# A change to a kernel

A Trainium2 kernel in raw Bass. Each change is traced through the code before it is run; then its result is given, and at the end why.

## The inputs

From the reference program:

~~~python
kernel_name = 'mk_decoder_preln_d2_seqx_r8_5e5c4a'
~~~

The reference program's inputs, by name, type and shape:

~~~text
x: float32 [4, 256, 256]
ctx_512: float32 [4, 256, 64]
L0_attn_q_w: float32 [2048, 256]
L0_attn_q_b: float32 [2048]
L0_attn_k_w: float32 [2048, 256]
L0_attn_k_b: float32 [2048]
L0_attn_v_w: float32 [2048, 256]
L0_attn_v_b: float32 [2048]
L0_attn_a_w: float32 [16, 256]
L0_attn_a_b: float32 [16]
L0_attn_b_w: float32 [16, 256]
L0_attn_b_b: float32 [16]
L0_attn_og_w: float32 [2048, 256]
L0_attn_o_w: float32 [256, 2048]
L0_attn_o_b: float32 [256]
L0_xattn_W_k: float32 [64, 64]
L0_xattn_b_k: float32 [64]
L0_xattn_ln_gamma: float32 [256]
L0_xattn_ln_beta: float32 [256]
L0_ffn_U: float32 [8, 256, 64]
L0_ffn_V: float32 [8, 64, 256]
L0_ffn_W1: float32 [256, 256]
L0_ffn_b1: float32 [256]
L0_ffn_W2: float32 [256, 8]
L0_ffn_b2: float32 [8]
L1_attn_Wqkv_w: float32 [768, 256]
L1_attn_Wqkv_b: float32 [768]
L1_attn_out_w: float32 [256, 256]
L1_attn_out_b: float32 [256]
L1_xattn_Wq: float32 [2048, 256]
L1_xattn_w_kc_q: float32 [16, 128, 192]
L1_xattn_w_kc_kv: float32 [16, 128, 64]
L1_xattn_W_qr: float32 [16, 192, 64]
L1_xattn_W_kr: float32 [16, 64, 64]
L1_xattn_Wo: float32 [256, 2048]
L1_ffn_w_gate: float32 [256, 8]
L1_ffn_w_gate_up: float32 [8, 256, 256]
L1_ffn_w_down: float32 [8, 128, 256]
L1_ffn_w_sh_gate_up: float32 [256, 1024]
L1_ffn_w_sh_down: float32 [512, 256]
~~~

## The kernel

This version passes the check below. Parts that the changes do not touch are left out, as marked.

~~~python
from contextlib import ExitStack, contextmanager
import concourse.bass as bass
from concourse import mybir
F32 = mybir.dt.float32
F32R = mybir.dt.float32r
ALU = mybir.AluOpType
ACT = mybir.ActivationFunctionType
AX_X = mybir.AxisListType.X
ds = bass.ds
P = 128
B, S, D = 4, 256, 256
T = B * S
NT = T // P
KT = D // P
TB = S // P
LN_EPS = 1e-5
H0, D0, CHUNK = 16, 128, 64
NORM_FLOOR = (1e-12 ** 2) * D0
XC = 64
X0_EPS = 1e-6
X0_SCALE = 256 ** -0.5
FK, FR = 8, 64
FM = FK * FR // P
H1, D1 = 16, 16
# ... lines 25 to 31 stand in the diff
CHUNKS = 2 * HP2
STEPS = 2 * CHUNKS
NQ = 32
BLOCKS = Q2 // NQ
TILES = 2 * Q2 // P
A_AT = 24
WEIGHTS = "GGGGGGGGAAAAAAAAAAAAAAAAMMMM"
E6, I6, SH6 = 8, 128, 512
SF = SH6 // P
UNITS = E6 + SF
WOVEN = [(1, 0), (1, 1), (2, 0), (1, 2), (2, 1), (1, 3), (2, 2), (3, 0), (2, 3), (3, 1), (3, 2), (3, 3)]
def chunk(n):
    if n < 4:
        return n % 2, n // 2
    if n >= CHUNKS - 4:
        return HP2 - 2 + n % 2, (n - CHUNKS + 4) // 2
    return n // 2, n % 2
def step(s):
    p, c = chunk(s // 2)
    return p, 2 * c + s % 2
def first_use(p):
    return min(n for n in range(CHUNKS) if chunk(n)[0] == p)
def last_use(p):
# ... lines 55 to 77 left out
def lay_out(np, g):
# ... lines 79 to 88 left out
    return {
# ... lines 90 to 92 left out
        "o_w": g["L0_attn_o_w"].reshape(D, H0, D0).transpose(2, 1, 0),
# ... lines 94 to 124 left out
def constants(np):
# ... lines 126 to 131 left out
    sin_k, cos_k = tables(S, XC)
    sin_k[:, 0:XC // 2] *= -1
    sin_q, cos_q = [w.T for w in tables(S, Q2)]
# ... lines 135 to 142 left out
    return {
# ... lines 144 to 149 left out
        "ident": np.eye(P, dtype=np.float32),
        "mask": (0.5 * same).astype(np.float32),
    }
def decoder(nc, a, out):
    with ExitStack() as kept:
        def sb(name, shape, dt=F32):
            return kept.enter_context(nc.sbuf_tensor(name, shape, dt))
# ... lines 157 to 161 left out
        X = sb("X", [P, NT, D])
        HN = sb("HN", [P, NT, D])
        HT = sb("HT", [P, KT, T])
        ident = sb("ident", [P, P])
# ... lines 166 to 173 left out
        with ExitStack() as at_end:
            passing(at_end, "big_first_half", [P, 8192])
            down_hi, down_lo = [passing(at_end, n, [P, E6, D], F32R) for n in ("down_hi", "down_lo")]
            act_hi, act_lo = [passing(at_end, n, [P, 3, S], F32R) for n in ("act_hi", "act_lo")]
# ... lines 178 to 185 left out
        work = sb("work", [P, 9216])
# ... lines 187 to 189 left out
        o_w = sb("o_w", [P, H0, D])
# ... lines 191 to 199 left out
        bt = work[:, 7 * T:7 * T + 6 * NT * H0].rearrange("p (n c) -> p n c", n=6)
# ... lines 201 to 203 left out
        qkT = work[:, 0:2 * T].rearrange("p (n t) -> p n t", n=2)
        qk_tok = work[:, 2 * T:3 * T].rearrange("p (t c) -> p t c", t=4)
        attn = work[:, 3 * T:4 * T].rearrange("p (t i) -> p t i", t=NT)
        v_tok = work[:, 4 * T:6 * T].rearrange("p (j t d) -> p j t d", j=2, t=NT)
        gate = work[:, 6 * T:8 * T].rearrange("p (j t d) -> p j t d", j=2, t=NT)
        tanh_g = work[:, 8 * T:8 * T + 256].rearrange("p (n d) -> p n d", n=2)
        qkv_b = work[:, 8 * T + 256:9 * T].rearrange("p (j c) -> p j c", j=2)
        gated = HN[:, 0:NT // 2, :].rearrange("p (t o) d -> p t o d", t=NT // 2).rearrange("p t o (u d) -> p (t o u) d", u=2)
        w_new = HN[:, NT // 2:NT, :].rearrange("p t d -> p (t d)")
        w_first = o_w[:, 0:KT * 4 * D0 // D, :].rearrange("p h d -> p (h d)")
# ... lines 214 to 219 left out
        ctx_tok = work[:, 3 * T:3 * T + NT * XC].rearrange("p (t c) -> p t c", t=NT)
        ctxT = work[0:XC, 2 * T:3 * T]
# ... lines 222 to 226 left out
        cos_k = work[:, 0:2 * XC].rearrange("p (t c) -> p t c", t=TB)
        sin_k = work[:, 2 * XC:4 * XC].rearrange("p (t c) -> p t c", t=TB)
        rot_k = work[:, 4 * XC:4 * XC + NT * XC].rearrange("p (t c) -> p t c", t=NT)
        lat2 = work[:, 5 * T:6 * T].rearrange("p (t c) -> p t c", t=NT)
        lat = sb("lat", [P, NT, XC])
        latT = sb("latT", [P, T])
        x_sim = work[:, 0:1024].rearrange("p (n t j) -> p n t j", n=2, t=TB)
        x_e = work[:, 1024:2048].rearrange("p (n t j) -> p n t j", n=2, t=TB)
        x_oT = work[0:XC, 2048:2560].rearrange("p (n i) -> p n i", n=2)
# ... lines 236 to 246 left out
        f_h = work[:, 2560:3072].rearrange("p (m t) -> p m t", m=KT)
        f_vx = work[:, 3072:4096].rearrange("p (m t) -> p m t", m=FM)
        f_ax = work[:, 4096:5120].rearrange("p (m t) -> p m t", m=FM)
        f_aT = work[0:FK, 5120:5376]
        f_al = sb("f_al", [P, 3, TB, FK])
        f_st = sb("f_st", [P, 3, TB])
        FH = bank[6][:, :].rearrange("p (m t) -> p m t", m=KT)
        FL = bank[6][:, 0:TB * FK].rearrange("p (t k) -> p t k", t=TB)
        FT = bank[6][0:FK, 0:S]
        FA = [b[:, :].rearrange("p (m t) -> p m t", m=2) for b in bank[2:4]]
        FX = FA
        FO = bank[4][:, :].rearrange("p (t d) -> p t d", t=TB)
        wo_T = o_w[:, :, :]
        Mw = o_w[:, 0:H2 // 2, :]
        WP = bank[0:2]
        kc_kv = big[:, 8192:8192 + H2 * XC].rearrange("p (h c) -> p h c", h=H2)
        qr_T = big[:, 9216:9216 + H2 * Q2].rearrange("p (m q) -> p m q", m=HP2)
        kr_T = big[:, 6144:6144 + HP2 * P].rearrange("p (m c) -> p m c", m=HP2)
        wq = big[:, 12288:12288 + H2 * D].rearrange("p (h i) -> p h i", h=H2)
        wkc = work[:, 5376:5376 + H2 * Q2].rearrange("p (h q) -> p h q", h=H2)
        A = big[:, 0:HP2 * KT * 2 * Q2].rearrange("p (m k c) -> p m k c", m=HP2, k=KT)
        a_b = sb("a_b", [P, 6])
        a_bs = sb("a_bs", [P, 6])
# ... lines 270 to 286 stand in the diff
        AB = bank[1][:, :].rearrange("p (m t) -> p m t", m=KT)
        AB_last = bank[2][:, :].rearrange("p (m t) -> p m t", m=KT)
        rope = big[:, 6144:6144 + 6 * S].rearrange("p (n s) -> p n s", n=6)
        l_pr = work[:, 0:3072].rearrange("p (n t) -> p n t", n=6)
        l_rot = work[:, 3072:4608].rearrange("p (o t) -> p o t", o=TILES)
        l_p = work[:, 4608:6656].rearrange("p (n t l) -> p n t l", n=4, t=TB)
        l_pT = work[:, 6656:7680].rearrange("p (j l t) -> p j l t", j=2, l=TB)
        l_cT = big[:, 8192:16384].rearrange("p (m t) -> p m t", m=HP2)
        l_nm = sb("l_nm", [P, 4, TB])
        l_sum = sb("l_sum", [P, 4, TB])
        l_rc = sb("l_rc", [P, 4, TB])
        LQ = bank[0:2]
        LU = bank[2]
        LS = [b[:, :].rearrange("p (t l) -> p t l", t=TB) for b in bank[3:5]]
        LT = [b[:, :].rearrange("p (l t) -> p l t", l=TB) for b in bank[5:7]]
        LC = bank[7][:, :].rearrange("p (n t) -> p n t", n=2)
        LF = [bank[n] for n in (0, 1, 0, 1, 3, 4, 5, 3)]
        LNB = [bank[n] for n in (2, 2, 6, 7)]
        e_gate = sb("e_gate", [P, KT, E6])
        e_rev = sb("e_rev", [P, E6])
        e_gu = big[:, 0:4096].rearrange("p (k e f) -> p k e f", k=KT, e=E6)
        e_sgu = big[:, 4096:6144].rearrange("p (k f) -> p k f", k=KT)
        e_dn = big[:, 6144:8192].rearrange("p (e d) -> p e d", e=E6)
        e_r = work[:, 8704:8704 + 6 * NT * E6].rearrange("p (n t e) -> p n t e", n=6, t=NT)
        e_s = sb("e_s", [P, 6, NT])
        e_comb = sb("e_comb", [P, NT, E6])
        e_th = work[:, 4608:5120].rearrange("p (n t) -> p n t", n=2)
        e_sg = work[:, 5120:5632].rearrange("p (n t) -> p n t", n=2)
        e_act = work[:, 5632:6144].rearrange("p (n t) -> p n t", n=2)
# ... lines 316 to 327 left out
        with ExitStack() as mid:
            f_wvu = passing(mid, "f_wvu", [P, 2048])
            gam_row = passing(mid, "gam_row", [P, S])
            bet_row = passing(mid, "bet_row", [P, S])
# ... lines 332 to 440 left out
        as_nm = sem("as_nm")
        as_exp = sem("as_exp")
        at_mm = sem("at_mm")
        at_ev = sem("at_ev")
        at_od = sem("at_od")
        as_rc = sem("as_rc")
        ap_ok = sem("ap_ok")
# ... lines 448 to 498 left out
        def _(sp):
            for b in range(B):
                sp.dma_start(X[:, TB * b:TB * b + TB, :], xv[:, TB * b:TB * b + TB, :]).then_inc(ld_x[b], 16)
                if b == 0:
                    sp.dma_start(ident[:, :], a["ident"]).then_inc(ld_c, 16)
# ... lines 504 to 517 left out
            sp.dma_start(o_w[:], a["o_w"]).then_inc(ld_o, 16)
# ... lines 519 to 556 left out
        def _(pool):
            nc.gpsimd.memset(half[:, :], -0.5).then_inc(consts, 1)
            pool.wait_ge(consts, 1)
            def ln_power(s, b, place=None):
                at = TB * b if place is None else place
                pool.wait_ge(ln_ve, ln_before(s, b) + 1)
                nc.gpsimd.tensor_tensor(ln_r[:, at:at + TB], ln_var[:, at:at + TB], half[:, 0:TB],
# ... lines 564 to 572 left out
            for b in range(B):
                pool.wait_ge(h_hi, b + 1)
                nc.gpsimd.tensor_tensor(H_lo[:, :, b * S:b * S + S], HT[:, :, b * S:b * S + S],
                                        H_hi[:, :, b * S:b * S + S].bitcast(F32), ALU.subtract).then_inc(h_lo, 1)
            pool.wait_ge(ln_h, B)
            pool.wait_ge(ld_1, 16 * 4)
            nc.gpsimd.tensor_tensor(X[:, :, :], X[:, :, :], ob_row[:, :].unsqueeze(1).broadcast_to([P, NT, D]),
# ... lines 580 to 593 left out
            ln_power(1, 0)
            ln_power(1, 1)
            similarity_power(0)
            ln_power(2, 0)
            similarity_power(1)
            ln_power(1, 2)
            ln_power(2, 1)
            similarity_power(2)
            ln_power(1, 3)
            ln_power(2, 2)
            ln_power(3, 0)
            similarity_power(3)
            ln_power(2, 3)
            ln_power(3, 1)
            ln_power(3, 2)
            ln_power(3, 3)
            pool.wait_ge(fo_read, B)
            nc.gpsimd.memset(work[:, 2560:4672], 0.0).then_inc(consts, 1)
            pool.wait_ge(ln_h, 4 * B)
            pool.wait_ge(ld_4, 16 * 7)
            nc.gpsimd.tensor_tensor(X[:, :, :], X[:, :, :], aob_row[:, :].unsqueeze(1).broadcast_to([P, NT, D]),
                                    ALU.add).then_inc(x_bias, 1)
# ... lines 616 to 623 stand in the diff
                cols = slice(b * S, b * S + S)
                nc.gpsimd.tensor_tensor(x_lo[:, :, cols], HT[:, :, cols], x_hi[:, :, cols].bitcast(F32), ALU.subtract).then_inc(xl_ok, 1)
            def fused_lo(p, k):
                pool.wait_ge(ah_ok, KT * p + k + 1)
                nc.gpsimd.tensor_tensor(A_lo[:, p % 2, k, :], A[:, p, k, :], A_hi[:, p % 2, k, :].bitcast(F32), ALU.subtract).then_inc(al_ok, 1)
            for K in range(ALL):
                b, k = divmod(K, PAIRS)
                if b and k == OUT_AT:
                    ln_power(4, b - 1, 0)
                normalise(K)
                if b > 1 and k == 0:
                    latent_input_lo(b - 2)
                if A_AT < K <= A_AT + 4:
                    fused_lo((K - A_AT - 1) // KT, (K - A_AT - 1) % KT)
            def rotated(n):
                pool.wait_ge(lb_rot, TILES * n + 3)
                if n:
                    pool.wait_ge(lu_mm, n)
                nc.gpsimd.tensor_tensor(l_rot[:, 0:2, :], l_pr[:, 0:2, :], l_pr[:, 2:4, :], ALU.add)
                nc.gpsimd.tensor_tensor(l_rot[:, 2, :], l_pr[:, 4, :], l_pr[:, 5, :], ALU.add).then_inc(lb_add, 1)
            def scaled(s):
                pool.wait_ge(ls_rc, s + 1)
                for j in range(2):
                    n = (2 * s + j) % 4
                    nc.gpsimd.tensor_tensor(l_p[:, n], l_p[:, n], l_rc[:, n, :].unsqueeze(2).broadcast_to([P, TB, S]),
                                            ALU.mult).then_inc(lp_ok, 1)
            def layer_norm_lo(b):
                pool.wait_ge(e_hi, b + 1)
                cols = slice(b * S, b * S + S)
# ... lines 653 to 696 left out
        def _(v):
            link = Chain(v, dve)
            def ln_stats(s, b, place=None):
                at = TB * b if place is None else place
                two = slice(at, at + TB)
                for i in range(TB):
                    ins = nc.vector.bn_stats(ln_stat[:, at + i, :], X[:, ds(TB * b + i, 1), :].rearrange("p o c -> p (o c)"))
# ... lines 704 to 706 left out
                for i in range(TB):
                    ins = nc.vector.bn_aggr(ln_mv[:, at + i, :], ln_stat[:, at + i, :])
                link(ins)
                nc.vector.tensor_scalar(ln_var[:, two], ln_mv[:, two, 1], LN_EPS, None, ALU.add).then_inc(ln_ve, 1)
            def ln_apply(s, b, place=None):
                at = TB * b if place is None else place
                two = slice(at, at + TB)
                v.wait_ge(ln_pw, ln_before(s, b) + 1)
                link(nc.vector.scalar_tensor_tensor(out=ln_t[:, two], in0=ln_r[:, two], scalar=-0.5, in1=ln_r[:, two],
                                                    op0=ALU.mult, op1=ALU.mult))
                link(nc.vector.tensor_tensor(ln_t[:, two], ln_t[:, two], ln_var[:, two], ALU.mult))
                link(nc.vector.scalar_tensor_tensor(out=ln_rstd[:, two], in0=ln_t[:, two], scalar=1.5, in1=ln_r[:, two],
                                                    op0=ALU.add, op1=ALU.mult))
                for i in range(TB):
                    ins = nc.vector.tensor_scalar(HN[:, at + i:at + i + 1, :], X[:, ds(TB * b + i, 1), :],
                                                  ln_mv[:, at + i, 0:1], ln_rstd[:, at + i:at + i + 1],
# ... lines 723 to 732 left out
            nc.vector.tensor_tensor(kv[:, :, :], bank[3][:, :].rearrange("p (t c) -> p t c", t=NT),
                                    bk_row[:, :].unsqueeze(1).broadcast_to([P, NT, XC]), ALU.add).then_inc(kvn_ok, 1)
            hf = XC // 2
            for b in range(B):
                two = slice(TB * b, TB * b + TB)
                nc.vector.tensor_tensor(rot_k[:, two, 0:hf], ctx_tok[:, two, hf:XC], sin_k[:, :, 0:hf], ALU.mult)
                nc.vector.tensor_tensor(rot_k[:, two, hf:XC], ctx_tok[:, two, 0:hf], sin_k[:, :, hf:XC], ALU.mult)
                ins = nc.vector.tensor_tensor(lat[:, two, :], ctx_tok[:, two, :], cos_k, ALU.mult)
# ... lines 741 to 807 left out
            link(nc.vector.tensor_tensor(z.rearrange("p (t h) -> p t h", t=NT), PRB.rearrange("p (t h) -> p t h", t=NT),
                                         bb_row[:, :].unsqueeze(1).broadcast_to([P, NT, H0]), ALU.add))
# ... lines 810 to 834 left out
            def similarity(b):
# ... lines 836 to 862 left out
                nc.vector.tensor_reduce(x_nm[:, n, :], x_sim[:, n], AX_X, ALU.max, negate=True).then_inc(xs_nm, 1)
# ... lines 864 to 872 left out
            def mixture(b):
# ... lines 874 to 876 left out
                link(nc.vector.tensor_tensor(lg, FL, f_b2[:, :].unsqueeze(1).broadcast_to(wide), ALU.add))
                link(nc.vector.tensor_reduce(f_st[:, 0, :], lg, AX_X, ALU.max))
                nc.vector.tensor_tensor(lg, lg, f_st[:, 0, :].unsqueeze(2).broadcast_to(wide), ALU.subtract).then_inc(fl_ex, 1)
                v.wait_ge(fl_e, b + 1)
                link(nc.vector.tensor_reduce(f_st[:, 1, :], ex, AX_X, ALU.add))
                link(nc.vector.reciprocal(f_st[:, 2, :], f_st[:, 1, :]))
                nc.vector.tensor_tensor(al, ex, f_st[:, 2, :].unsqueeze(2).broadcast_to(wide), ALU.mult).then_inc(fl_al, 1)
# ... lines 884 to 937 left out
            ln_rows(2, 3)
            mixture(2)
            add_mixture(1)
            ln_stats(3, 1)
            weigh(2)
            ln_apply(3, 1)
            mixture(3)
            add_mixture(2)
            ln_stats(3, 2)
            weigh(3)
            ln_apply(3, 2)
            add_mixture(3)
            ln_rows(3, 3)
            def value_rows(b):
                v.wait_ge(av_tr, b + 1)
                for n in range(TB * KT):
                    src = bank[1][:, n * P:n * P + P].rearrange("p (g o c) -> p o g c", g=4, o=2)
                    for o in range(2):
                        ins = nc.vector.tensor_copy(a_vd[b % 2][n][:, o], src[:, o])
                ins.then_inc(av_ok, 1)
            def attend_rows(K):
                b, k = divmod(K, PAIRS)
# ... lines 960 to 975 stand in the diff
                if 1 <= b < B and k == OUT_AT + 1:
                    ln_apply(4, b - 1, 0)
            def attend_self(b):
                v.wait_ge(ao_mm, b + 1)
                xb = X[:, ds(TB * b, TB), :]
                src = AB if b < B - 1 else AB_last
# ... lines 982 to 988 stand in the diff
            def rope_wide(n, o):
                i = TILES * n + o
                v.wait_ge(lb_mm, i + 1)
                if o == 0 and n:
                    v.wait_ge(lb_add, n)
                nc.vector.tensor_tensor(l_pr[:, 2 * o:2 * o + 2, :].rearrange("p n (b s) -> p n b s", b=2),
                                        LQ[i % 2][:, :].rearrange("p (b s) -> p b s", b=2).unsqueeze(1).broadcast_to([P, 2, 2, S]),
                                        rope[:, 2 * o:2 * o + 2, :].unsqueeze(2).broadcast_to([P, 2, 2, S]),
                                        ALU.mult).then_inc(lb_rot, 1)
            def rope_mixed(n):
                i = TILES * n + 2
                v.wait_ge(lb_mm, i + 1)
                src = LQ[i % 2][:, :].rearrange("p (b s) -> p b s", b=2)
                out = l_pr[:, 4:6, :].rearrange("p n (b s) -> p n b s", b=2)
                low, high = slice(0, P // 2), slice(P // 2, P)
                nc.vector.tensor_tensor(out[:, 0], src, rope[:, 4, :].unsqueeze(1).broadcast_to([P, 2, S]), ALU.mult)
                for at, to in ((low, high), (high, low)):
                    ins = nc.vector.tensor_tensor(out[to, 1], src[at], rope[at, 5, :].unsqueeze(1).broadcast_to([P // 2, 2, S]),
                                                  ALU.mult)
                ins.then_inc(lb_rot, 1)
            def query_lo(n):
                for j in range(2):
                    at, to = slice(XC * j, XC * j + XC), slice(XC - XC * j, 2 * XC - XC * j)
                    v.wait_ge(lu_hi, 2 * n + j + 1)
                    nc.vector.tensor_tensor(l_u[to, n % 2, j, :], LU[at, :], l_u[at, n % 2, j, :].bitcast(F32),
                                            ALU.subtract).then_inc(lu_ok, 1)
            def row_max(s):
                for j in range(2):
                    v.wait_ge(ls_mm, 2 * s + j + 1)
                    nc.vector.tensor_reduce(l_nm[:, (2 * s + j) % 4, :], LS[j], AX_X, ALU.max, negate=True).then_inc(ls_nm, 1)
            def row_scale(s):
                two = slice(2 * s % 4, 2 * s % 4 + 2)
                v.wait_ge(ls_exp, 2 * s + 2)
                nc.vector.reciprocal(l_rc[:, two, :], l_sum[:, two, :]).then_inc(ls_rc, 1)
# ... lines 1023 to 1062 left out
            def first_best(p, best, one, sc, mi):
                wide = [P, NT, E6]
                link(nc.vector.tensor_reduce(best, p, AX_X, ALU.max))
                link(nc.vector.tensor_tensor(sc, p, best.unsqueeze(2).broadcast_to(wide), ALU.is_equal))
                link(nc.vector.tensor_tensor(sc, sc, e_rev[:, :].unsqueeze(1).broadcast_to(wide), ALU.mult))
                link(nc.vector.tensor_reduce(mi, sc, AX_X, ALU.max))
                link(nc.vector.tensor_tensor(one, sc, mi.unsqueeze(2).broadcast_to(wide), ALU.is_equal))
# ... lines 1070 to 1072 left out
            def route_logits():
                v.wait_ge(er_mm, B)
                link(nc.vector.tensor_reduce(mx, EL, AX_X, ALU.max))
                nc.vector.tensor_tensor(lg, EL, mx.unsqueeze(2).broadcast_to(wide), ALU.subtract).then_inc(er_sub, 1)
            def route_first():
                v.wait_ge(er_exp, 1)
                link(nc.vector.tensor_reduce(sm, ex, AX_X, ALU.add))
                link(nc.vector.reciprocal(rc, sm))
                link(nc.vector.tensor_tensor(p, ex, rc.unsqueeze(2).broadcast_to(wide), ALU.mult))
# ... lines 1082 to 1086 left out
            def route_weights():
# ... lines 1088 to 1092 left out
                link(nc.vector.tensor_tensor(e_comb[:, :, :], p, rc.unsqueeze(2).broadcast_to(wide), ALU.mult))
# ... lines 1094 to 1166 left out
        def _(act):
            def ln_columns(s, b, src):
                act.wait_ge(ln_tr, ln_before(s, b) + 1)
                nc.scalar.copy(HT[:, :, ds(S * b, S)], src[:, :].rearrange("p (k t) -> p k t", k=KT)).then_inc(ln_ht, 1)
            def weights_hi(h, j, after, src=w_new):
# ... lines 1172 to 1174 left out
                nc.scalar.copy(W_hi[:, j].rearrange("p k c -> p (k c)"), src).then_inc(w_hi, 1)
            for b in range(B):
                if b == 1:
                    weights_hi(0, 0, False, w_first)
                if b == 2:
                    act.wait_ge(ld_cx, 16 * 7)
                    for n in range(2):
                        act.wait_ge(kvt_mm, n + 1)
                        nc.scalar.activation(kvT[:, 512 * n:512 * n + 512], bank[n][0:XC, :], ACT.Identity,
                                             bias=bk_col[:, :]).then_inc(kvt_ok, 1)
                ln_columns(0, b, bank[6 + b % 2])
                act.wait_ge(ln_ht, b + 1)
                nc.scalar.copy(H_hi[:, :, b * S:b * S + S], HT[:, :, b * S:b * S + S]).then_inc(h_hi, 1)
            def squares(h, j, t, after):
# ... lines 1189 to 1191 left out
                for n in range(2):
                    ins = nc.scalar.activation(sq_out[:, n, :], qk_tok[:, t % 4, n * D0:n * D0 + D0], ACT.Square,
                                               accum_out=sumsq[:, j, n, t:t + 1])
                ins.then_inc(sq_ok, 1)
            def columns(h, n):
                act.wait_ge(tq_mm, 4 * h + n + 1)
                nc.scalar.copy(qkT[:, :, n * S:n * S + S], TQ).then_inc(tq_ok, 1)
            def head_out(g):
                for n in range(2):
                    act.wait_ge(tr_mm, 2 * g + n + 1)
                    nc.scalar.copy(outT[:, ds(g, 1), 512 * n:512 * n + 512].rearrange("p o t -> p (o t)"),
# ... lines 1203 to 1224 left out
            for n in range(2):
                act.wait_ge(lat_mm, n + 1)
                nc.scalar.copy(latT[:, 512 * n:512 * n + 512], bank[4 + n][:, :]).then_inc(latT_ok, 1)
            z, m, u, w, lw, c = [bt[:, n, :] for n in range(6)]
            act.wait_ge(bt_abs, 1)
            nc.scalar.activation(u, c, ACT.Exp, scale=-1.0).then_inc(bt_exp, 1)
# ... lines 1231 to 1242 left out
            def context_out(b):
                act.wait_ge(xo_mm, b + 1)
                nc.scalar.activation(x_oT[:, b % 2, :], XO[0:XC, 0:S], ACT.Copy, scale=X0_SCALE).then_inc(xo_ok, 1)
            def context_exp(b):
                n = b % 2
                act.wait_ge(xs_nm, b + 1)
                for t in range(TB):
                    ins = nc.scalar.activation(x_e[:, n, t, :], x_sim[:, n, t, :], ACT.Exp, bias=x_nm[:, n, t:t + 1],
                                               accum_out=x_sum[:, n, t:t + 1])
                ins.then_inc(xs_exp, 1)
            def hidden(b):
                act.wait_ge(fh_mm, b + 1)
                for m in range(KT):
                    ins = nc.scalar.activation(f_h[:, m, :], FH[:, m, :], ACT.Relu, bias=f_b1[:, m:m + 1])
                ins.then_inc(fh_ok, 1)
            def ranks(b, n):
                act.wait_ge(fx_mm, 2 * b + n + 1)
                nc.scalar.copy(f_vx[:, 2 * n:2 * n + 2, :], FX[n]).then_inc(fx_ok, 1)
            def mixture_exp(b):
                act.wait_ge(fl_ex, b + 1)
                nc.scalar.activation(f_al[:, 1], f_al[:, 0], ACT.Exp).then_inc(fl_e, 1)
            def mixture_columns(b):
                act.wait_ge(fa_tr, b + 1)
                nc.scalar.copy(f_aT, FT).then_inc(fa_T, 1)
            def keep_fused(i):
                act.wait_ge(wp_mm, i + 1)
                m = WEIGHTS[:i].count(WEIGHTS[i])
                if WEIGHTS[i] == "G":
                    ins = nc.scalar.copy(Gw[:, m], WP[i % 2][:, 0:TILES * P].rearrange("p (o c) -> p o c", o=TILES))
                elif WEIGHTS[i] == "A":
                    ins = nc.scalar.copy(A[:, m // KT, m % KT, :], WP[i % 2][:, 0:2 * Q2])
                else:
                    ins = nc.scalar.copy(Mw[:, 2 * m:2 * m + 2, :], WP[i % 2][:, :].rearrange("p (m d) -> p m d", m=2))
# ... lines 1276 to 1329 left out
            ln_columns(3, 2, turned)
            keep_next(18, 27)
            def next_columns(b, kind):
                act.wait_ge(a_mm, 3 * b + kind + 1)
                if kind == 0:
                    for m in range(KT):
                        ins = nc.scalar.activation(a_q[:, b % 2, m, :], AB[:, m, :], ACT.Identity, bias=a_bs[:, m:m + 1],
                                                   scale=D1 ** -0.5)
                elif kind == 1:
                    for o in range(2):
                        for m in range(KT):
                            ins = nc.scalar.activation(a_k[b % 2][:, o, m, :], AB[:, m, :], ACT.Identity,
                                                       bias=a_bs[:, 2 + 2 * o + m:3 + 2 * o + m], scale=a_par[:, o:o + 1])
                else:
                    for m in range(KT):
                        ins = nc.scalar.activation(a_vT[:, m, :], AB[:, m, :], ACT.Identity, bias=a_b[:, 4 + m:5 + m])
                ins.then_inc(a_ok, 1)
            act.wait_ge(a_bias, 1)
            for kind in range(3):
                next_columns(0, kind)
            ln_columns(3, B - 1, bank[7])
            def context_columns(b, m):
                act.wait_ge(ac_mm, KT * b + m + 1)
# ... lines 1353 to 1372 stand in the diff
                    latent_columns(b - 1, bank[1])
                if A_AT <= K < A_AT + 4:
                    fused_hi((K - A_AT) // KT, (K - A_AT) % KT)
            def latent_columns(b, src):
                act.wait_ge(ln_tr, ln_before(4, b) + 1)
                nc.scalar.copy(x_hi[:, :, S * b:S * b + S], src[:, :].rearrange("p (k t) -> p k t", k=KT)).then_inc(xh_ok, 1)
                nc.scalar.copy(HT[:, :, S * b:S * b + S], src[:, :].rearrange("p (k t) -> p k t", k=KT)).then_inc(ln_ht, 1)
            def fused_hi(p, k):
# ... lines 1381 to 1387 stand in the diff
                act.wait_ge(lu_mm, n + 1)
                for j in range(2):
                    at = slice(XC * j, XC * j + XC)
                    nc.scalar.copy(l_u[at, n % 2, j, :], LU[at, :]).then_inc(lu_hi, 1)
            def step_exps(s):
                for j in range(2):
                    act.wait_ge(ls_nm, 2 * s + j + 1)
                    n = (2 * s + j) % 4
                    for t in range(TB):
                        ins = nc.scalar.activation(l_p[:, n, t, :], LS[j][:, t, :], ACT.Exp, bias=l_nm[:, n, t:t + 1],
                                                   accum_out=l_sum[:, n, t:t + 1])
                    ins.then_inc(ls_exp, 1)
            def turned(s, j):
                act.wait_ge(lt_mm, 2 * s + j + 1)
                nc.scalar.copy(l_pT[:, j], LT[j]).then_inc(lt_ok, 1)
            def attended(s):
                p, b = step(s)
                act.wait_ge(lv_mm, s + 1)
                nc.scalar.copy(l_cT[:, p, b * S:b * S + S], LC[:, s % 2, :]).then_inc(lc_ok, 1)
            def layer_norm_hi(b):
                ln_columns(5, b, LNB[b])
                act.wait_ge(ln_ht, ln_before(5, b) + 1)
                nc.scalar.copy(E_hi[:, :, b * S:b * S + S], HT[:, :, b * S:b * S + S]).then_inc(e_hi, 1)
            def unit_hi(u):
                nc.scalar.copy(unit_part(u, UE_hi, US_hi), unit_weights(u)).then_inc(u_hi, 1)
            nc.scalar.copy(lat_hi[:, :], latT[:, :]).then_inc(lat_r, 1)
            latent_columns(B - 1, bank[3])
            query_hi(0)
            for s in range(STEPS + 2):
# ... lines 1417 to 1430 left out
                if s == 6:
                    act.wait_ge(ld_s, 16)
                    nc.scalar.copy(shared_hi[:, :, :], e_sdn[:, :, :]).then_inc(ds_hi, 1)
# ... lines 1434 to 1443 left out
            def route_exp():
                act.wait_ge(er_sub, 1)
                nc.scalar.activation(e_r[:, 1], e_r[:, 0], ACT.Exp).then_inc(er_exp, 1)
            def down_weights_hi(n):
                nc.scalar.copy(down_hi[:, 4 * n:4 * n + 4], e_dn[:, 4 * n:4 * n + 4]).then_inc(d_hi, 1)
            def gated_hi(U, n, after):
# ... lines 1450 to 1452 left out
                nc.scalar.copy(act_hi[:, n % 3], e_act[:, n % 2]).then_inc(ea_hi, 1)
# ... lines 1454 to 1477 left out
        def _(pe):
            mm = nc.tensor.matmul
            def ln_turn(s, b, dst, place=None, behind=1):
# ... lines 1481 to 1483 left out
                for t in range(TB):
                    for k in range(KT):
                        ins = nc.tensor.transpose(dst[:, k * S + t * P:k * S + t * P + P],
                                                  HN[:, (TB * b if place is None else place) + t, k * P:k * P + P],
                                                  ident[:, :])
# ... lines 1489 to 1502 left out
            def project_tile(h, j, t, after):
# ... lines 1504 to 1509 left out
                cols = slice(t * P, t * P + P)
# ... lines 1511 to 1515 left out
            def turn_queries(h, n, after):
# ... lines 1517 to 1519 left out
                for c in range(2):
                    for t in range(2):
                        ins = nc.tensor.transpose(TQ[:, c, t * P:t * P + P], qk_tok[:, (2 * n + t) % 4, c * D0:c * D0 + D0], ident[:, :])
# ... lines 1523 to 1543 left out
            def turn_head(g, n):
                pe.wait_ge(gated_ok, 2 * g + n + 1)
                for t in range(4 * n, 4 * n + 4):
                    ins = nc.tensor.transpose(OV[n][:, t % 4, :], gated[:, t, :], ident[:, :])
# ... lines 1548 to 1565 left out
            for t in range(NT):
                ins = nc.tensor.transpose(bank[4 + t // 4][:, t % 4 * P:t % 4 * P + P], lat2[:, t, :], ident[:, :])
# ... lines 1568 to 1587 left out
            def context_product(b):
                pe.wait_ge(ln_ht, ln_before(1, b) + 1)
                for k in range(KT):
                    ins = mm(XO[0:XC, 0:S], kv[:, TB * b + k, :], HT[:, k, b * S:b * S + S],
                             start=(k == 0), stop=(k == KT - 1))
                ins.then_inc(xo_mm, 1)
            def context_similarity(b):
# ... lines 1595 to 1597 left out
                for t in range(TB):
                    ins = mm(XS[:, t, :], x_oT[:, b % 2, t * P:t * P + P], kvT[:, b * S:b * S + S],
                             start=True, stop=True)
                ins.then_inc(xs_mm, 1)
            def out_tile(t, part):
                if t >= 2 and part == 0:
                    pe.wait_ge(o_read, t - 1)
                for h in range(H0 // 2 * part, H0 // 2 * part + H0 // 2):
                    ins = mm(bank[t % 2][:, 0:D], outT[:, h, t * P:t * P + P], o_w[:, h, :],
# ... lines 1607 to 1609 left out
            def ffn_hidden(b):
# ... lines 1611 to 1613 left out
                for m in range(KT):
                    for k in range(KT):
                        ins = mm(FH[:, m, :], f_w1[:, k, m * P:m * P + P], HT[:, k, b * S:b * S + S],
                                 start=(k == 0), stop=(k == KT - 1))
                ins.then_inc(fh_mm, 1)
            def ffn_ranks(b, n):
                if b:
                    pe.wait_ge(fa_ok, 2 * b - 1 + n)
                for m in range(2):
                    for k in range(KT):
                        ins = mm(FX[n][:, m, :], f_v[:, k, (2 * n + m) * P:(2 * n + m + 1) * P], HT[:, k, b * S:b * S + S],
# ... lines 1625 to 1632 left out
            def ffn_alpha(b):
                pe.wait_ge(fl_al, b + 1)
                for t in range(TB):
                    ins = nc.tensor.transpose(FT[:, t * P:t * P + P], f_al[:, 2, t, :], ident[:, :])
# ... lines 1637 to 1689 left out
            def project(b, kind):
                if kind:
                    pe.wait_ge(a_ok, 3 * b + kind)
                elif not b:
                    pe.wait_ge(ln_ht, ln_before(3, 0) + 1)
                else:
                    pe.wait_ge(av_ok, b)
                    pe.wait_ge(ln_ht, 4 * B + max(0, b - 2))
                if kind < 3:
                    for m in range(KT):
                        for k in range(KT):
                            ins = mm(AB[:, m, :], a_w[:, k, kind * D + m * P:kind * D + m * P + P], HT[:, k, b * S:b * S + S],
                                     start=(k == 0), stop=(k == KT - 1))
                    ins.then_inc(a_mm, 1)
                else:
                    for t in range(TB):
                        for m in range(KT):
                            ins = nc.tensor.transpose(bank[1][:, t * D + m * P:t * D + m * P + P], a_vT[:, m, t * P:t * P + P], ident[:, :])
                    ins.then_inc(av_tr, 1)
# ... lines 1709 to 1789 left out
            pe.wait_ge(wp_ok, len(WEIGHTS))
            for kind in range(3):
                project(0, kind)
            turn(3, 3)
            def pair_scores(K):
                b, k = divmod(K, PAIRS)
                if k == 0:
                    pe.wait_ge(a_ok, 3 * b + 2)
                if K >= 2:
                    pe.wait_ge(as_exp, 2 * K - 2)
                for t in range(TB):
                    for n in (2 * K, 2 * K + 1):
                        m, o, g = n % H1 // 8, n % 8 // 4, n % 4
                        rows = slice(32 * g, 32 * g + 32)
                        ins = mm(AS[n % 4][:, t, :], a_q[rows, b % 2, m, t * P:t * P + P], a_k[b % 2][rows, o, m, :],
                                 start=True, stop=True)
                        if t == TB - 1:
                            ins.then_inc(as_mm, 1)
            def pair_turn(K):
                for i, n in enumerate((2 * K, 2 * K + 1)):
                    pe.wait_ge(ap_ok, n + 1)
                    if K:
# ... lines 1812 to 1818 stand in the diff
                pe.wait_ge(at_ev, 2 * Q + 2)
                pe.wait_ge(at_od, 2 * Q + 2)
                if k == 0:
                    pe.wait_ge(av_ok, b + 1)
                if k % 2 == 0 and Q:
                    pe.wait_ge(ac_T, Q // 2)
                for l in range(TB):
                    for n in range(4 * Q, 4 * Q + 4):
                        m, o, g = n % H1 // 8, n % 8 // 4, n % 4
                        ins = mm(AC[32 * g:32 * g + 32, m, :], a_v[b % 2][:, l, n % H1, :], a_pT[:, n % 8, l, :],
                                 start=(o == 0 and l == 0), stop=(o == 1 and l == TB - 1))
                if k % 2:
                    ins.then_inc(ac_mm, 1)
            def project_out(b, dst):
                pe.wait_ge(ac_T, KT * b + KT)
                for t in range(TB):
                    for c in range(KT):
                        ins = mm(dst[:, t, :], a_cT[:, c, t * P:t * P + P], a_ow[:, c, :], start=(c == 0), stop=(c == KT - 1))
                ins.then_inc(ao_mm, 1)
            pe.wait_ge(consts, 2)
            project(0, 3)
            def latent_tile(n, o):
                p, c = chunk(n)
                i = TILES * n + o
                if o == 0 and n == first_use(p):
                    pe.wait_ge(al_ok, KT * p + KT)
                if o == 0:
                    pe.wait_ge(xl_ok, 2 * c + 2)
                if i >= 2:
                    pe.wait_ge(lb_rot, i - 1)
                for k in range(KT):
                    for m, (a_part, x_part) in enumerate(((A_hi, x_hi), (A_hi, x_lo), (A_lo, x_hi))):
# ... lines 1851 to 1862 stand in the diff
                    pe.wait_ge(av_ok, min(b + 2, B))
                    project_out(b - 1, AB)
# ... lines 1865 to 1876 stand in the diff
            def latent_query(n):
                pe.wait_ge(lb_add, n + 1)
                if n:
                    pe.wait_ge(lu_ok, 2 * n)
                for o in range(TILES):
                    ins = mm(LU[:, :], Gw[:, chunk(n)[0], o, :], l_rot[:, o, :], start=(o == 0), stop=(o == TILES - 1))
                ins.then_inc(lu_mm, 1)
            def step_scores(s):
                b, n = step(s)[1], s // 2
                at = S * (b % 2)
                pe.wait_ge(lu_ok, 2 * n + 2)
                if s:
                    pe.wait_ge(ls_exp, 2 * s)
                for j in range(2):
                    for t in range(TB):
                        for m, part in enumerate((lat_hi, lat_lo)):
                            ins = mm(LS[j][:, t, :], l_u[:, n % 2, j, at + t * P:at + t * P + P], part[:, b * S:b * S + S],
                                     start=(m == 0), stop=(m == 1))
                    ins.then_inc(ls_mm, 1)
            def step_turn(s, j):
                pe.wait_ge(lp_ok, 2 * s + j + 1)
                if s:
                    pe.wait_ge(lt_ok, 2 * s - 1 + j)
                for l in range(TB):
                    for t in range(TB):
                        ins = nc.tensor.transpose(LT[j][:, l, t * P:t * P + P], l_p[:, (2 * s + j) % 4, t, l * P:l * P + P], ident[:, :])
# ... lines 1903 to 1920 left out
            def expert_up(b, u, after):
# ... lines 1922 to 1928 left out
                for gu in range(2):
                    for k in range(KT):
                        w_hi, w_lo = unit_part(u, UE_hi, US_hi), unit_part(u, UE_lo, US_lo)
                        for m, (w_part, x_part) in enumerate(((w_hi, E_hi), (w_hi, E_lo), (w_lo, E_hi))):
                            ins = mm(EG[u % 2][:, gu, :], w_part[:, k, gu, :], x_part[:, k, ds(b * S, S)],
# ... lines 1934 to 1952 left out
            pe.wait_ge(at_ev, ALL)
# ... lines 1954 to 2024 left out
def kernel(**inputs):
# ... lines 2026 to 2037 left out
    out = nc.dram_tensor("out_x", (B, S, D), F32, kind="ExternalOutput").ap()
    decoder(nc, args, out)
    return run_bass_kernel_spmd(nc, [feeds], core_ids=[0]).results[0]["out_x"]
~~~

## The check

Each version is built for the chip and then run in the instruction-level simulator with its race detector on. The run must end, and the outputs must be finite and agree with the reference within bounds. A version can fail by a data race, a semaphore race, a deadlock, NaN or inf, wrong values, a read of memory that it has not written, or a refusal by the build. The simulator fills memory that was never written with NaN and refuses most reads of bytes that still belong to an earlier tile.

## Change 1, to the kernel above

~~~diff
--- before.py
+++ after.py
@@ -25,7 +25,9 @@
 HM = P // D1
 PAIRS = H1 // 2
 ALL = PAIRS * B
-OUT_AT = 4
+OUT_AT = 5
+BEHIND = 3
+RING = 8
 LN_AT = 7
 H2, K2, Q2, R2 = 16, 128, 192, 64
 HP2 = H2 // 2
@@ -270,17 +272,18 @@
         a_par = sb("a_par", [P, 2])
         aob_row = sb("aob_row", [P, D])
         a_q = work[:, 0:1024].rearrange("p (j m t) -> p j m t", j=2, m=KT)
-        a_k = [work[:, at:at + 1024].rearrange("p (o m t) -> p o m t", o=2, m=KT) for at in (1024, 7744)]
+        a_k = [work[:, 1024:2048].rearrange("p (o m t) -> p o m t", o=2, m=KT),
+               o_w[:, H0 // 2:H0 // 2 + 4, :].rearrange("p (o m) t -> p o m t", o=2)]
         a_vT = work[:, 2048:2560].rearrange("p (m t) -> p m t", m=KT)
         a_v = [work[:, at:at + 1024].rearrange("p (l n c) -> p l n c", l=TB, n=H1) for at in (2560, 3616)]
         a_vd = [[work[:, at + n * 256:at + n * 256 + 288].rearrange("p (o c) -> p o c", o=2)[:, :, 0:P]
                  .rearrange("p o (g c) -> p o g c", g=4)[:, :, :, 0:D1] for n in range(TB * KT)] for at in (2560, 3616)]
-        a_p = work[:, 4672:7744].rearrange("p (n t s) -> p n t s", n=6, t=TB)
+        a_p = work[:, 4672:4672 + RING * TB * S].rearrange("p (n t s) -> p n t s", n=RING, t=TB)
         a_cT = HN[:, TB:2 * TB, :]
         a_pT = big[:, 8192:12288].rearrange("p (n l t) -> p n l t", n=8, l=TB)
-        a_nm = sb("a_nm", [P, 6, TB])
-        a_sum = sb("a_sum", [P, 6, TB])
-        a_rc = sb("a_rc", [P, 6, TB])
+        a_nm = sb("a_nm", [P, RING, TB])
+        a_sum = sb("a_sum", [P, RING, TB])
+        a_rc = sb("a_rc", [P, RING, TB])
         AS = [b[:, :].rearrange("p (t s) -> p t s", t=TB) for b in (bank[2], bank[3], bank[0], bank[6])]
         AT = [b[:, :].rearrange("p (l t) -> p l t", l=TB) for b in bank[4:6]]
         AC = bank[7][:, :].rearrange("p (m t) -> p m t", m=KT)
@@ -616,8 +619,8 @@
             def normalise(K):
                 pool.wait_ge(as_rc, K + 1)
                 for n in (2 * K, 2 * K + 1):
-                    nc.gpsimd.tensor_tensor(a_p[:, n % 6], a_p[:, n % 6],
-                                            a_rc[:, n % 6, :].unsqueeze(2).broadcast_to([P, TB, S]), ALU.mult).then_inc(ap_ok, 1)
+                    nc.gpsimd.tensor_tensor(a_p[:, n % RING], a_p[:, n % RING],
+                                            a_rc[:, n % RING, :].unsqueeze(2).broadcast_to([P, TB, S]), ALU.mult).then_inc(ap_ok, 1)
             def latent_input_lo(b):
                 pool.wait_ge(xh_ok, b + 1)
                 pool.wait_ge(ln_ht, ln_before(4, b) + 1)
@@ -960,16 +963,16 @@
                 for n in (2 * K, 2 * K + 1):
                     if K < ALL:
                         v.wait_ge(as_mm, n + 1)
-                        nc.vector.tensor_reduce(a_nm[:, n % 6, :], AS[n % 4], AX_X, ALU.max, negate=True).then_inc(as_nm, 1)
+                        nc.vector.tensor_reduce(a_nm[:, n % RING, :], AS[n % 4], AX_X, ALU.max, negate=True).then_inc(as_nm, 1)
                     if 1 <= K <= ALL and n == 2 * K:
-                        two = slice((2 * K - 2) % 6, (2 * K - 2) % 6 + 2)
+                        two = slice((2 * K - 2) % RING, (2 * K - 2) % RING + 2)
                         v.wait_ge(as_exp, 2 * K)
                         nc.vector.reciprocal(a_rc[:, two, :], a_sum[:, two, :]).then_inc(as_rc, 1)
                 if b < B - 1 and k == 3:
                     value_rows(b + 1)
-                if 2 <= K <= ALL + 1:
-                    v.wait_ge(at_mm, 2 * (K - 2) + 2)
-                    nc.vector.tensor_copy(a_pT[:, 2 * ((K - 2) % 4) + 1], AT[1]).then_inc(at_od, 1)
+                if BEHIND <= K < ALL + BEHIND:
+                    v.wait_ge(at_mm, 2 * (K - BEHIND) + 2)
+                    nc.vector.tensor_copy(a_pT[:, 2 * ((K - BEHIND) % 4) + 1], AT[1]).then_inc(at_od, 1)
                 if 1 <= b < B and k == OUT_AT:
                     attend_self(b - 1)
                     ln_stats(4, b - 1, 0)
@@ -982,7 +985,7 @@
                 link(nc.vector.tensor_tensor(xb, xb, src, ALU.add))
                 v.sem_inc(ao_read, 1)
             value_rows(0)
-            for K in range(ALL + 2):
+            for K in range(ALL + BEHIND):
                 if K == PAIRS:
                     v.wait_ge(x_bias, 2)
                 attend_rows(K)
@@ -1353,20 +1356,20 @@
                 nc.scalar.copy(a_cT[:, m, :], AC[:, m, :]).then_inc(ac_T, 1)
             def attend_exps(K):
                 b, k = divmod(K, PAIRS)
-                if 2 <= K <= ALL + 1:
-                    act.wait_ge(at_mm, 2 * (K - 2) + 1)
-                    nc.scalar.copy(a_pT[:, 2 * ((K - 2) % 4)], AT[0]).then_inc(at_ev, 1)
+                if BEHIND <= K < ALL + BEHIND:
+                    act.wait_ge(at_mm, 2 * (K - BEHIND) + 1)
+                    nc.scalar.copy(a_pT[:, 2 * ((K - BEHIND) % 4)], AT[0]).then_inc(at_ev, 1)
                 for n in (2 * K, 2 * K + 1):
                     if K < ALL:
                         act.wait_ge(as_nm, n + 1)
                         for t in range(TB):
-                            ins = nc.scalar.activation(a_p[:, n % 6, t, :], AS[n % 4][:, t, :], ACT.Exp,
-                                                       bias=a_nm[:, n % 6, t:t + 1], accum_out=a_sum[:, n % 6, t:t + 1])
+                            ins = nc.scalar.activation(a_p[:, n % RING, t, :], AS[n % 4][:, t, :], ACT.Exp,
+                                                       bias=a_nm[:, n % RING, t:t + 1], accum_out=a_sum[:, n % RING, t:t + 1])
                         ins.then_inc(as_exp, 1)
-                    if n == 2 * K and b and k == 3:
+                    if n == 2 * K and b and k == 4:
                         context_columns(b - 1, 1)
-                    if n == 2 * K and k == 7:
-                        context_columns(b, 0)
+                    if n == 2 * K and b and k == 0:
+                        context_columns(b - 1, 0)
                 if b < B - 1 and k < 3:
                     next_columns(b + 1, k)
                 if 1 <= b < B and k == LN_AT:
@@ -1381,7 +1384,7 @@
                 if p >= 2:
                     act.wait_ge(lb_mm, TILES * last_use(p - 2) + TILES)
                 nc.scalar.copy(A_hi[:, p % 2, k, :], A[:, p, k, :]).then_inc(ah_ok, 1)
-            for K in range(ALL + 2):
+            for K in range(ALL + BEHIND):
                 attend_exps(K)
             context_columns(B - 1, 1)
             def query_hi(n):
@@ -1812,7 +1815,7 @@
                         pe.wait_ge((at_ev, at_od)[i], K)
                     for l in range(TB):
                         for t in range(TB):
-                            ins = nc.tensor.transpose(AT[i][:, l, t * P:t * P + P], a_p[:, n % 6, t, l * P:l * P + P], ident[:, :])
+                            ins = nc.tensor.transpose(AT[i][:, l, t * P:t * P + P], a_p[:, n % RING, t, l * P:l * P + P], ident[:, :])
                     ins.then_inc(at_mm, 1)
             def quad_values(Q):
                 b, k = divmod(Q, PAIRS // 2)
@@ -1851,12 +1854,12 @@
                         ins = mm(LQ[i % 2][:, :], a_part[:, p % 2, k, o * P:o * P + P], x_part[:, k, 512 * c:512 * c + 512],
                                  start=(k == 0 and m == 0), stop=(k == KT - 1 and m == 2))
                 ins.then_inc(lb_mm, 1)
-            for K in range(ALL + 3):
+            for K in range(ALL + BEHIND + 1):
                 b, k = divmod(K, PAIRS)
                 if K < ALL:
                     pair_scores(K)
-                if 2 <= K <= ALL + 1:
-                    pair_turn(K - 2)
+                if BEHIND <= K < ALL + BEHIND:
+                    pair_turn(K - BEHIND)
                 if b < B - 1 and k < 4:
                     project(b + 1, k)
                 if 1 <= b < B and k == OUT_AT:
@@ -1865,12 +1868,12 @@
                 if 1 <= b < B and k == LN_AT:
                     pe.wait_ge(ao_read, b)
                     ln_turn(4, b - 1, bank[1], 0, 0)
-                if K >= 4 and K % 2 == 0:
-                    quad_values(K // 2 - 2)
+                if K >= BEHIND + 2 and (K - BEHIND) % 2 == 0:
+                    quad_values((K - BEHIND) // 2 - 1)
                 if K == ALL:
                     pe.wait_ge(as_exp, H1 * B)
                     latent_tile(0, 0)
-                if K == ALL + 1:
+                if K == ALL + 2:
                     pe.wait_ge(ln_ht, ln_before(4, B - 2) + 1)
                     latent_tile(0, 1)
             project_out(B - 1, AB_last)
~~~

### Trace

**Step 1. Hunks.**
- Constants: OUT_AT 4→5, BEHIND=3, RING=8.
- Views: `a_k[1]` moves from work[7744:8768] to o_w[:, 8:12]. `a_p` grows to 8 slots, work[4672:8768]. `a_nm`, `a_sum` and `a_rc` get 8 slots.
- Pool `normalise`: indices use % RING.
- DVE `attend_rows`: ring indices, and the AT[1] copy lags by 3. The loop runs ALL+3 = 35 trips.
- ACT `attend_exps`: the AT[0] copy lags by 3. `context_columns(b-1,1)` moves to k==4 and `context_columns(b-1,0)` to the next batch's k==0. 35 trips.
- PE: `pair_turn` ring index, turn lag 3, quad_values at odd K≥5, `latent_tile(0,1)` at K==34, 36 trips.

**Step 2. Shapes and space.** `a_p` ends at 4672+8·512 = 8768, inside 9216. o_w is [128,16,256], so heads 8:12 hold 1024 floats, and "(o m) t" gives [P,2,2,256], which matches S=256. `Mw` takes heads 0:8, so it is disjoint. The small tiles grow by 2·2·4 = 16 bytes each, three times. Operands of `pair_scores` keep the same start rows 32g. Nothing illegal appears.

**Step 3. Who else holds o_w[8:12]?** `wo_T` covers it and feeds the fused weights. PE runs `pe.wait_ge(wp_ok, len(WEIGHTS))` before `project(0, kind)`, and ACT first writes `a_k[1]` in trip 1 after a later `a_mm`, so the weight matmuls are finished. Whether a left-out DMA reuses heads 8:12 (for instance for `e_sdn`) cannot be decided from the printed lines.

**Step 4. Ring reuse of a_p.** ACT trip K writes pair K over pair K-4. In the same trip it first waits `at_mm` ≥ 2(K-3)+1. At K=4 that is 3, so both transposes of pair 0 (counts 1 and 2) are complete, since PE matmuls complete in program order. At K=31 the wait is 57 and pair 27 ends at 56. Closed. For `a_rc`, DVE trip K writes pair K-1 over pair K-5; trip K-1 waited `at_mm` for pair K-4, whose turn waited `ap_ok`, so Pool has finished pair K-5.

**Step 5. a_pT, eight slots.** Pair j goes to slots 2(j%4) and the next one. Quad Q reads pairs 2Q and 2Q+1 at PE trip 2Q+5. Overwriting by pair 2Q+4 needs its turn at PE trip 2Q+7, later on the same queue. Closed by `act.wait_ge(at_mm, 2 * (K - BEHIND) + 1)` for ACT's slot and `v.wait_ge(at_mm, 2 * (K - BEHIND) + 2)` for DVE's.

**Step 6. AC and a_cT.** `context_columns(b-1,0)` at ACT trip 8b needs ac_mm = 2b-1, from quad 4b-3 at PE trip 8b-1. `context_columns(b-1,1)` at trip 8b+4 needs quad 4b-1 at PE trip 8b+3. quad 4b-2 at PE trip 8b+1 waits ac_T 2b-1, produced at ACT trip 8b. quad 4b at PE trip 8b+5 waits ac_T 2b, from ACT trip 8b+4. `project_out(b-1)` at PE trip 8b+5 waits the same count. The next a_cT write is behind quad 4b+1 at PE trip 8b+7, after project_out. At the tail, K=32 gives `context_columns(3,0)`, and (3,1) follows the loop. No cycle is seen.

**Step 7. a_v, two buffers. Is the old batch fully read before the new one is written?** The quad schedule moved by one trip while the value production did not. DVE keeps:
`if b < B - 1 and k == 3: value_rows(b + 1)`, whose only wait is `v.wait_ge(av_tr, b + 1)` in its own argument.
Take K=11, so b=1, k=3:
- DVE calls value_rows(2), waits av_tr ≥ 3, and writes `a_vd[0]`, which is a_v[0] at work[2560:...].
- PE trip 11 issues pair_scores(11), pair_turn(8), then `project(2, 3)`, whose transposes increment av_tr to 3, and only then `quad_values((11-3)//2-1)` = quad_values(3).
- quad_values(3) has b=0, k=3, so its matmuls read `a_v[0][:, l, n % H1, :]` for heads 12 to 15.

The increment that releases the DVE write stands before the reads on the PE queue. In-order completion of the PE gives only that the transposes are finished, and says nothing about matmuls issued after them.

**Step 8. Does any other wait hold DVE back?** Before value_rows in trip 11, DVE waits as_mm 23 and 24 and as_exp 22. Those come from pair_scores(11), also ahead of quad 3 in PE trip 11, and from ACT exps. DVE trip 10 waited at_mm for pair 7. None of them depends on quad 3. In the other direction, quad 3 waits at_ev ≥ 8 and at_od ≥ 8, which ACT and DVE met in trip 10, and k=3 skips the `av_ok` wait. So nothing orders the reads of a_v[0] against the writes in either direction.

**Step 9. The old schedule for comparison.** The old `quad_values(K // 2 - 2)` gave Q=3 at K=10, one PE trip before project(2,3), so av_tr implied that quad 3 had completed. The shift to K=11 removes exactly that. The same happens at K=19 (b=2): value_rows(3) writes a_v[1] while quad 7 of batch 1 reads a_v[1].

Do the addresses truly meet? The copy writes the D1=16 value columns in each head's block, and n=12..15 in a_v are among the heads that value_rows(2) fills for every l. The bytes overlap.

**Step 10. Remaining places.** bank[1]: project_out at k=5 waits `av_ok` min(b+2,B), met by DVE trip k=3. ln_turn at k=7 waits ao_read, and ln_apply is at k=6. Closed. latent_tile(0,1) at K=34 follows the wait on ln_ht. LQ[0] is bank 0, freed by `as_exp` ≥ 64. Final quad 15 falls at K=35, inside the 36 trips; `project_out` follows it.

**Step 11. Weighing.** Queues, rings and counts hold and no deadlock is seen. The a_v double buffer is unordered at K=11 and again at K=19. It exists on every schedule as a missing edge, whether or not the values come out damaged, so the race detector should report it before any comparison of outputs. The forecast is a data race between the VectorE copies of value_rows(2) and the TensorE reads of quad_values(3). The unseen tenants of o_w[8:12] are a lesser doubt.

Verdict before the run: it fails with a data race (chance of passing: 4 in 100).

### Result

The version failed with a data race.

~~~text
RaceCondition: Single-core race (core 0)
WRITE(work) without proper synchronization with prior op READ(work) which is PE instruction #2035, but this WRITE is only synchronized with PE instructions through #2034.
Prior Instruction I-6028 :  PE Matmult wait:S[at_od]>=8 out=[dt.float32@bank7_set+256:[[512, 32], [1, 256]]] in=[dt.float32@big_set+10240:[[16384, 128], [1, 256]], dt.float32@work_set+2944:[[9216, 128], [1, 32]]] start_tensor_calc=False stop_tensor_calc=False tile_size=(128, 32) tile_position=(0, 0) 
Current Instruction I-1703 : DVE TensorCopy out=[dt.float32@work_set+2960:[[9216, 128], [32, 4], [1, 16]]] in=[dt.float32@bank1_set+144:[[512, 128], [32, 4], [1, 16]]] 
~~~

## Trying a fix

Step 7 found this fault. The message agrees: the PE Matmult (tile_size=(128, 32), `at_od` >= 8) reads work+2944 in quad_values(3); the DVE TensorCopy writes work+2960 in value_rows(2), ordered only through PE #2034. The repair needs an edge from the last quad, whose count is `ac_mm`.

~~~diff
--- before.py
+++ after.py
@@ -954,4 +954,6 @@
             def value_rows(b):
                 v.wait_ge(av_tr, b + 1)
+                if b >= 2:
+                    v.wait_ge(ac_mm, KT * (b - 1))
                 for n in range(TB * KT):
                     src = bank[1][:, n * P:n * P + P].rearrange("p (g o c) -> p o g c", g=4, o=2)
~~~

Quads 3 and 7 raise `ac_mm` to 2 and 4, the counts that value_rows(2) and value_rows(3) now await, so both overwrites follow every old read. No cycle appears: quad 3 needs `at_ev` and `at_od` at 8, reached in trip 10. All `ac_mm` increments stand in order on the PE queue, so the count is unambiguous. The remaining risk is a fault hidden behind this one, chiefly an unseen tenant of `o_w[:, 8:12]`. Passing is likely. Chance of passing: 85 in 100.

The patched version passed the check.

The run confirms that the `ac_mm` wait closes the race in the simulator; the patched version was not run on a chip. It is a cure: counts 2 and 4 are the last reads of the old rows, and `b >= 2` spares the first fills. It gives up the overlap of those VectorE copies with quads 3 and 7. By the code, calling `quad_values` ahead of `project(b + 1, k)` in the PE trip could also serve (not run).

## Why change 1 failed

The rule comes from the code, with the in-order completion of matmuls stated by the Trainium skill's page "TensorE: Matmul & The Clock Gate": an increment on a matmul or transpose covers the PE work issued up to it and nothing behind it. Before the change, `quad_values(K // 2 - 2)` stood a trip ahead of the releasing transposes. A chip can be harmed: engines are ordered only by semaphores, so DVE may replace values still to be read (not run).

The trace in hindsight. Step 7 decided it, with step 8 closing the other DVE waits: as_mm 23 and 24 and as_exp 22, none ordered after quad 3. Step 9 gives the earlier order and the second pair at K=19. The failing run shows only the pair at K=11; in the patched version the same line orders both. The doubt of step 3 over other tenants of `o_w[:, H0 // 2:H0 // 2 + 4, :]` rested on left-out lines; the patched version keeps that view and passes in the simulator.

To carry over. When a software-pipelined consumer is delayed by a trip, recheck each double buffer whose refill is released by a semaphore from the consumer's own queue: the releasing instruction must still come after the last read of the old contents, or the refill needs another wait that can be met only after that read.
